# A change to a kernel

A Trainium2 kernel in raw Bass for eight cores. Each change is traced through the code before it is run; then its result is given, and at the end why.

## The inputs

From the reference program:

~~~python
kernel_name = 'mk_decoder_postln_d1_seqx_r8_7a4528'
~~~

The reference program's inputs, by name, type and shape, before any split over the cores:

~~~text
x: float32 [4, 256, 512]
ctx_4096: float32 [4, 1601, 512]
L0_attn_wq: float32 [512, 6144]
L0_attn_wkv: float32 [512, 8256]
L0_attn_wo: float32 [4096, 512]
L0_xattn_Wq: float32 [512, 512]
L0_xattn_bq: float32 [512]
L0_xattn_Wk: float32 [512, 512]
L0_xattn_bk: float32 [512]
L0_ffn_w_gate: float32 [256, 512]
L0_ffn_s_wgate: float32 [256]
L0_ffn_w_up: float32 [256, 512]
L0_ffn_s_wup: float32 [256]
L0_ffn_w_down: float32 [512, 256]
L0_ffn_s_wdown: float32 [512]
L0_ffn_inv_gate: float32 [512]
L0_ffn_inv_up: float32 [512]
L0_ffn_inv_inter: float32 [256]
~~~

## The kernel

This version passes the check below.

~~~python
from contextlib import ExitStack
import concourse.bass as bass
from concourse import mybir
ALU = mybir.AluOpType
ACT = mybir.ActivationFunctionType
F32 = mybir.dt.float32
F32R = mybir.dt.float32r
BF16 = mybir.dt.bfloat16
AX_X = mybir.AxisListType.X
CORES = 8
P = 128
B, S, D = 4, 256, 512
HALVES = CORES // B
ROWS = S // HALVES
DC = D // P
H, DH = 32, 128
PAIRS = H // 2
DQ = 192
SCALE = DQ ** -0.5
NEG = -1e30
CTX = 1601
KEY_TILES = -(-CTX // P)
KEYS = KEY_TILES * P
CHUNKS = 4
TILES_OF = [KEY_TILES // CHUNKS] * (CHUNKS - 1) + [KEY_TILES - (CHUNKS - 1) * (KEY_TILES // CHUNKS)]
FIRST_TILE = [sum(TILES_OF[:j]) for j in range(CHUNKS)]
CHUNK_AT = [P * t for t in FIRST_TILE]
VALID = [P * t for t in TILES_OF[:-1]] + [CTX - CHUNK_AT[-1]]
WIDTHS = [w + w % 2 for w in VALID]
XSCALE = D ** -0.5
FI = 256
QMAX = 127.0
MAGIC = 12582912.0
LIMIT = 10.0
EPS = 1e-5
PIECE = 1024
RAW = 8
CTX_FIRST = 3
CTX_PIECES = -(-DC * sum(WIDTHS) // PIECE)
ROW_PIECES = (KEY_TILES + 1) // 2
def stream_order():
    by_turn = [[("q", 0), ("k", 0), ("v", 0)]]
    for p in range(PAIRS):
        now = [(m, p + 1) for m in "qkv"] if p + 1 < PAIRS else [("rows", j) for j in range(3)]
        now.append(("o", p))
        if CTX_FIRST <= p < CTX_FIRST + CTX_PIECES:
            now.append(("cols", p - CTX_FIRST))
        by_turn.append(now)
    last = [("rows", j) for j in range(3, ROW_PIECES)] + [("xq", 0), ("xq", 1), ("xk", 0), ("xk", 1)]
    return by_turn, last + [("ffn", j) for j in range(3)]
BY_TURN, LAST = stream_order()
ORDER = [k for now in BY_TURN for k in now] + LAST
INDEX = {k: n for n, k in enumerate(ORDER)}
def whole(k):
    return k in (("q", 0), ("xq", 0), ("xq", 1), ("xk", 0), ("xk", 1))
def high_engine(k):
    return None if whole(k) else "dve" if k[0] == "cols" else "act"
def low_engine(k):
    return None if whole(k) else "pool" if k[0] in ("o", "cols") else "dve"
def count_on(engine_of, k):
    return sum(engine_of(j) == engine_of(k) for j in ORDER[:INDEX[k] + 1])
def width(k):
    if k == ("cols", CTX_PIECES - 1):
        return DC * sum(WIDTHS) - PIECE * (CTX_PIECES - 1)
    return D if k == ("rows", ROW_PIECES - 1) else PIECE
class Chain:
    def __init__(self, engine, semaphore):
        self.engine, self.semaphore, self.n = engine, semaphore, 0
    def step(self, ins):
        self.n += 1
        ins.then_inc(self.semaphore, 1)
    def settle(self):
        self.engine.wait_ge(self.semaphore, self.n)
def build(nc, x_cols, x_rows, mask_in, w_stream, ctx_cols, ctx_rows, xa_bq, xa_bk, ffn_rows, ident_in, out):
    ctx = ExitStack()
    with ctx:
        def sb(name, shape, dt):
            return ctx.enter_context(nc.sbuf_tensor(name, shape, dt))
        def sem(name):
            return ctx.enter_context(nc.semaphore(name))
        raw = sb("raw", [P, RAW, PIECE], F32)
        w_hi = sb("w_hi", [P, 8, PIECE], F32R)
        w_lo = sb("w_lo", [P, 8, PIECE], F32R)
        cols_w = DC * sum(WIDTHS)
        cols_hi = sb("cols_hi", [P, cols_w], F32R)
        cols_lo = sb("cols_lo", [P, cols_w], F32R)
        x_f = sb("x_f", [P, PIECE], F32)
        xt = sb("xt", [P, 2, PIECE], F32R)
        qkt = sb("qkt", [P, 2, 2, 3 * P], F32R)
        v = sb("v", [P, 2, 4 * P], F32)
        q_rows = sb("q_rows", [P, 2 * P], F32)
        prob = sb("prob", [P, 2, S], F32)
        pt = sb("pt", [P, 4 * P], F32)
        at = sb("at", [P, 2, 2 * P], F32R)
        mask = sb("mask", [P, S], F32)
        ident = sb("ident", [P, P], F32)
        x_own = sb("x_own", [P, D], F32)
        x1 = sb("x1", [P, D], F32)
        x2 = sb("x2", [P, D], F32)
        xs = sb("xs", [P, KEYS], F32)
        rows = sb("rows", [P, 4 * D + FI], F32)
        qp = sb("qp", [P, 2, DC, P], F32R)
        qit = sb("qit", [P, 2, P], F32R)
        small = sb("small", [P, 128], F32)
        zeros = sb("zeros", [P, 512], BF16)
        nbias = small[:, 0:4]
        rsum = small[:, 4:8]
        rinv = small[:, 8:12]
        bq = small[:, 12:16]
        bk = small[:, 16:20]
        mx = small[:, 20:24]
        cb = small[:, 24:25]
        xbias = small[:, 25:27]
        warm = small[:, 35:37]
        xsums = small[:, 28:32]
        xsum = small[:, 32:33]
        xinv = small[:, 33:34]
        gmax, gneg, gw, gsum = (small[:, 70 + 2 * i:72 + 2 * i] for i in range(4))
        xtop = small[:, 78:79]
        neg_magic, magic = small[:, 34:35], small[:, 38:39]
        stats = small[:, 40:52]
        mv = small[:, 52:54]
        rstd, minus_half, var = small[:, 54:55], small[:, 55:56], small[:, 68:69]
        qsc = small[:, 56:68]
        x_f4 = x_f[:, :].rearrange("p (c t) -> p c t", c=DC)
        xt4 = xt[:, :, :].rearrange("p h (c t) -> p h c t", c=DC)
        x1t = pt[:, :].rearrange("p (c t) -> p c t", c=DC)
        qt = v[:, 0, :].rearrange("p (c t) -> p c t", c=DC)
        ptx = xt[:, :, :].rearrange("p s (h n) -> p s h n", h=2)
        qt8 = qp[:, :, :, :]
        raw_f = raw[:, :, :].rearrange("p s n -> p (s n)")
        inv_x = rows[:, 0:2 * D].rearrange("p (w d) -> p w d", w=2)
        inv_i = rows[:, 2 * D:2 * D + FI]
        s_first = 2 * D + FI
        s_ffn = [rows[:, a:a + w] for a, w in ((s_first, FI), (s_first + FI, FI), (s_first + 2 * FI, D))]
        xq = raw_f[:, 0:2 * D].rearrange("p (w d) -> p w d", w=2)
        silu = raw_f[:, 3 * D:3 * D + FI]
        in_xs = raw_f[:, 3 * D + FI:4 * D]
        x_bf = raw_f[:, 4 * D:4 * D + D // 2].bitcast(BF16)
        in_bf = raw_f[:, 5 * D:5 * D + FI // 2].bitcast(BF16)
        y = raw_f[:, 6 * D:7 * D]
        bank = [ctx.enter_context(nc.psum_tensor(f"bank{i}", [P, 512], F32)) for i in range(8)]
        o_bank, qk_bank, v_bank, t_bank, pv_bank = bank[0], bank[1:3], bank[3], bank[5], bank[6]
        s_bank = [bank[4], bank[7]]
        last_pv_bank = [pv_bank, v_bank]
        q_bank = [bank[7], bank[3], bank[1], bank[2]]
        x1t_bank = [bank[5], bank[6]]
        qp_bank = [bank[4], bank[6], bank[5], bank[0]]
        cb_bank = bank[3]
        xs_bank = [bank[1], bank[2], bank[5], bank[7]]
        early_bank, late_bank = bank[0], [bank[6], bank[1]]
        xp_bank = [bank[3], bank[4]]
        gate_t_bank, up_t_bank = [bank[1], bank[6]], [bank[2], bank[0]]
        gu_bank, dn_bank = [bank[4], bank[3]], [bank[7], bank[2]]
        idle_bank = bank[5]
        landed = [sem(f"landed{i}") for i in range(RAW)]
        consts_in = sem("consts_in")
        own_cols_in = sem("own_cols_in")
        other_cols_in = sem("other_cols_in")
        first_q_in = sem("first_q_in")
        ident_set = sem("ident_in")
        warm_set = sem("warm_set")
        zeros_set = sem("zeros_set")
        scale_done = sem("scale_done")
        half_set = sem("half_set")
        var_done = sem("var_done")
        rstd_done = sem("rstd_done")
        own_in = sem("own_in")
        x_hi = sem("x_hi")
        x_lo = sem("x_lo")
        ffn_rows_in = sem("ffn_rows_in")
        hi_done = {"act": sem("hi_by_act"), "dve": sem("hi_by_dve")}
        lo_done = {"dve": sem("lo_by_dve"), "pool": sem("lo_by_pool")}
        q_mm = sem("q_mm")
        q_out = sem("q_out")
        qk_mm = sem("qk_mm")
        qk_hi = sem("qk_hi")
        qk_lo = sem("qk_lo")
        v_mm = sem("v_mm")
        v_out = sem("v_out")
        s_mm = sem("s_mm")
        masked = sem("masked")
        exped = sem("exped")
        inverted = sem("inverted")
        normed = sem("normed")
        t_mm = sem("t_mm")
        pt_out = sem("pt_out")
        pv_mm = sem("pv_mm")
        at_hi = sem("at_hi")
        at_lo = sem("at_lo")
        o_mm = sem("o_mm")
        step = sem("step")
        x1_done = sem("x1_done")
        x1t_mm = sem("x1t_mm")
        x1t_out = sem("x1t_out")
        xq_mm = sem("xq_mm")
        xq_out = sem("xq_out")
        cb_mm = sem("cb_mm")
        qp_mm = sem("qp_mm")
        qp_hi = sem("qp_hi")
        qp_lo = sem("qp_lo")
        xs_mm = sem("xs_mm")
        pad_set = sem("pad_set")
        xb_done = sem("xb_done")
        gneg_done = sem("gneg_done")
        gw_done = sem("gw_done")
        x_exp = sem("x_exp")
        xt_mm = sem("xt_mm")
        xp_hi = sem("xp_hi")
        xp_lo = sem("xp_lo")
        xpv_mm = sem("xpv_mm")
        magic_set = sem("magic_set")
        xb_cast = sem("xb_cast")
        smooth = sem("smooth")
        ffn_scaled = sem("ffn_scaled")
        quant_gate = sem("quant_gate")
        quant_up = sem("quant_up")
        gate_t_mm = sem("gate_t_mm")
        up_t_mm = sem("up_t_mm")
        gate_out = sem("gate_out")
        up_out = sem("up_out")
        gu_mm = sem("gu_mm")
        silu_done = sem("silu_done")
        qi_done = sem("qi_done")
        qi_mm = sem("qi_mm")
        qi_out = sem("qi_out")
        dn_mm = sem("dn_mm")
        y_done = sem("y_done")
        stored = sem("stored")
        def source(k):
            if k[0] == "cols":
                return ctx_cols[k[1]][:, 0:width(k)]
            if k[0] == "rows":
                return ctx_rows[k[1]][:, 0:width(k)]
            if k[0] in "qkvo":
                return w_stream[4 * k[1] + "qkvo".index(k[0])]
            return w_stream[4 * PAIRS + {"xq": 0, "xk": 2, "ffn": 4}[k[0]] + k[1]]
        Q_SLOT, K_SLOT, V_SLOT, O_SLOT = 0, 2, 4, 6
        ROWS_IN = [(K_SLOT, (qk_mm, 2 * PAIRS - 2)), (V_SLOT, (v_mm, PAIRS - 1)), (Q_SLOT, (q_mm, PAIRS - 1)),
                   (K_SLOT + 1, (qk_mm, 2 * PAIRS)), (V_SLOT + 1, (v_mm, PAIRS)), (Q_SLOT + 1, (q_mm, PAIRS)),
                   (O_SLOT, (o_mm, PAIRS - 1))]
        def w_slot(k):
            return ROWS_IN[k[1]][0] if k[0] == "rows" else {"q": Q_SLOT, "k": K_SLOT, "v": V_SLOT, "o": O_SLOT}[k[0]] + k[1] % 2
        def parts(k):
            if k[0] in ("cols", "ffn"):
                a, w = PIECE * k[1], width(k)
                return cols_hi[:, a:a + w], cols_lo[:, a:a + w]
            return tuple(w[:, w_slot(k), split_cols(k)] for w in (w_hi, w_lo))
        def split_cols(k):
            return slice(D if k == ("k", 0) else 0, width(k))
        def raw_of(k):
            return raw[:, INDEX[k] % RAW, 0:width(k)]
        def free(k):
            if k[0] == "rows":
                return ROWS_IN[k[1]][1]
            if k[0] == "ffn":
                last_column = PIECE * (k[1] + 1) - 1
                return xs_mm, sum(DC * at <= last_column for at in CHUNK_AT)
            if k[0] == "cols" or k[1] < 2:
                return None
            return {"q": (q_mm, k[1] - 1), "k": (qk_mm, 2 * (k[1] - 1)), "v": (v_mm, k[1] - 1), "o": (o_mm, k[1] - 1)}[k[0]]
        def raw_free(k):
            if k == ("k", 0):
                return qk_mm, 2
            if whole(k):
                return {"q": (q_mm, 1), "xq": (xq_mm, DC), "xk": (qp_mm, DC)}[k[0]]
            return low_count(k)
        def landing(k):
            n = INDEX[k]
            return landed[n % RAW], 16 * (n // RAW + 1)
        def high_count(k):
            return hi_done[high_engine(k)], count_on(high_engine, k)
        def low_count(k):
            return lo_done[low_engine(k)], count_on(low_engine, k)
        block = ctx.enter_context(nc.Block())
        @block.sync
        def _(sp):
            x_dram = x_cols.rearrange("p (c t) -> p c t", c=DC)
            sp.dma_start(x_f4[:, :, P:S], x_dram[:, :, P:S]).then_inc(own_cols_in, 16)
            half = PIECE // 2
            sp.dma_start(raw_of(ORDER[0])[:, 0:half], source(ORDER[0])[:, 0:half]).then_inc(first_q_in, 16)
            sp.dma_start(raw_of(ORDER[0])[:, half:PIECE], source(ORDER[0])[:, half:PIECE]).then_inc(landed[0], 16)
            sp.dma_start(x_f4[:, :, 0:P], x_dram[:, :, 0:P]).then_inc(other_cols_in, 16)
            for n, k in enumerate(ORDER):
                if n == 0:
                    continue
                if n == INDEX[("v", 0)]:
                    sp.dma_start(ident[:, :], ident_in).then_inc(ident_set, 16)
                if n == INDEX[("q", 1)]:
                    sp.dma_start(mask[:, :], mask_in).then_inc(consts_in, 16)
                    sp.dma_start(bq, xa_bq).then_inc(consts_in, 16)
                    sp.dma_start(bk, xa_bk).then_inc(consts_in, 16)
                if n == INDEX[("o", 0)]:
                    sp.dma_start(x_own[:, :], x_rows).then_inc(own_in, 16)
                if n == INDEX[("o", PAIRS // 2)]:
                    sp.dma_start(rows[:, :], ffn_rows).then_inc(ffn_rows_in, 16)
                if n >= RAW:
                    sp.wait_ge(*raw_free(ORDER[n - RAW]))
                sp.dma_start(raw_of(k), source(k)).then_inc(landed[n % RAW], 16)
            for j in range(2):
                half = slice(j * D // 2, (j + 1) * D // 2)
                sp.wait_ge(y_done, j + 1)
                sp.dma_start(out[:, half], y[:, half]).then_inc(stored, 16)
            sp.wait_ge(stored, 32)
        @block.gpsimd
        def _(pool):
            def low(k):
                hi, lo = parts(k)
                pool.wait_ge(*high_count(k))
                pool.tensor_tensor(lo, raw_of(k)[:, split_cols(k)], hi.bitcast(F32), ALU.subtract).then_inc(lo_done["pool"], 1)
            for now in BY_TURN:
                for k in now:
                    if low_engine(k) == "pool":
                        low(k)
            def deviation(n):
                pool.wait_ge(var_done, n)
                pool.tensor_tensor(rstd, var, minus_half, ALU.pow).then_inc(rstd_done, 1)
            pool.wait_ge(half_set, 1)
            deviation(1)
            deviation(2)
            pool.wait_ge(ffn_rows_in, 16)
            pool.wait_ge(xb_cast, 1)
            pool.tensor_tensor(xq[:, 1, :], x_bf, inv_x[:, 1, :], ALU.mult).then_inc(smooth, 1)
            deviation(3)
        @block.scalar
        def _(act):
            def high(k):
                act.wait_ge(*(landing(k) if k[0] != "ffn" else (ffn_scaled, k[1] + 1)))
                if free(k):
                    act.wait_ge(*free(k))
                nc.scalar.copy(parts(k)[0], raw_of(k)[:, split_cols(k)]).then_inc(hi_done["act"], 1)
            def exp_scores(p):
                for h in range(2):
                    c = 2 * (p % 2) + h
                    act.wait_ge(masked, 2 * p + h + 1)
                    nc.scalar.activation(prob[:, h, :], s_bank[h][:, 0:S], ACT.Exp, bias=nbias[:, c:c + 1],
                                         scale=-1.0, accum_out=rsum[:, c:c + 1]).then_inc(exped, 1)
            def qk_high(p, h):
                act.wait_ge(qk_mm, 2 * p + h + 1)
                nc.scalar.copy(qkt[:, 0, h, :], qk_bank[h][:, 0:3 * P]).then_inc(qk_hi, 1)
            def q_copy(p):
                act.wait_ge(q_mm, p + 1)
                nc.scalar.copy(q_rows[:, :], v_bank[:, 0:S]).then_inc(q_out, 1)
            def v_copy(p):
                act.wait_ge(v_mm, p + 1)
                nc.scalar.copy(v[:, p % 2, :], v_bank[:, :]).then_inc(v_out, 1)
            def pt_copy(p):
                act.wait_ge(t_mm, p + 1)
                nc.scalar.copy(pt[:, :], t_bank[:, :]).then_inc(pt_out, 1)
            def at_high(p):
                act.wait_ge(pv_mm, p + 1)
                nc.scalar.copy(at[:, 0, :], pv_bank[:, 0:2 * P]).then_inc(at_hi, 1)
            def at_high_last(h):
                act.wait_ge(pv_mm, PAIRS + h)
                nc.scalar.copy(at[:, 0, h * P:(h + 1) * P], last_pv_bank[h][:, 0:P]).then_inc(at_hi, 1)
            act.wait_ge(warm_set, 1)
            nc.scalar.activation(warm[:, 1:2], warm[:, 0:1], ACT.Exp)
            act.wait_ge(own_cols_in, 16)
            act.wait_ge(other_cols_in, 16)
            nc.scalar.copy(xt[:, 0, :], x_f[:, :]).then_inc(x_hi, 1)
            high(("k", 0))
            q_copy(0)
            high(("v", 0))
            for p in range(PAIRS):
                mine = [k for k in BY_TURN[p + 1] if high_engine(k) == "act"]
                if p > 0:
                    exp_scores(p - 1)
                    q_copy(p)
                if p == 1:
                    high(("o", 0))
                if p == 0:
                    qk_high(p, 0)
                    high(mine[0])
                    qk_high(p, 1)
                    high(mine[1])
                    v_copy(p)
                    high(mine[2])
                    continue
                high(mine[0])
                high(mine[1])
                qk_high(p, 0)
                high(mine[2])
                qk_high(p, 1)
                pt_copy(p - 1)
                high(mine[3])
                if p + 1 < PAIRS:
                    v_copy(p)
                    at_high(p - 1)
                else:
                    at_high(p - 1)
                    exp_scores(p)
                    v_copy(p)
            pt_copy(PAIRS - 1)
            at_high_last(0)
            at_high_last(1)
            for j in range(3, ROW_PIECES):
                high(("rows", j))
            for j in range(2):
                act.wait_ge(x1t_mm, j + 1)
                nc.scalar.copy(x1t[:, 2 * j:2 * j + 2, :].rearrange("p c t -> p (c t)"), x1t_bank[j][:, 0:S])\
                    .then_inc(x1t_out, 1)
            act.wait_ge(consts_in, 48)
            for c in range(DC):
                act.wait_ge(xq_mm, c + 1)
                nc.scalar.activation(qt[:, c, :], q_bank[c][:, 0:P], ACT.Identity, bias=bq[:, c:c + 1])\
                    .then_inc(xq_out, 1)
            for c in range(DC):
                act.wait_ge(qp_mm, c + 1)
                nc.scalar.copy(qp[:, 0, c, :], qp_bank[c][:, 0:P]).then_inc(qp_hi, 1)
            act.wait_ge(pad_set, 1)
            def exp_context(j):
                g = j // 2
                act.wait_ge(xb_done, g + 1)
                nc.scalar.activation(xs[:, CHUNK_AT[j]:CHUNK_AT[j] + VALID[j]], xs_bank[j][:, 0:VALID[j]], ACT.Exp,
                                     bias=xbias[:, g:g + 1], scale=XSCALE,
                                     accum_out=xsums[:, j:j + 1]).then_inc(x_exp, 1)
            def xp_high(j):
                act.wait_ge(xt_mm, j + 1)
                if j >= 2:
                    act.wait_ge(xpv_mm, j - 1)
                w = TILES_OF[j] * P
                nc.scalar.copy(ptx[:, j % 2, 0, 0:w], xp_bank[j % 2][:, 0:w]).then_inc(xp_hi, 1)
            high(("ffn", 0))
            high(("ffn", 1))
            exp_context(0)
            exp_context(1)
            xp_high(0)
            high(("ffn", 2))
            xp_high(1)
            exp_context(2)
            exp_context(3)
            act.wait_ge(gneg_done, 1)
            nc.scalar.activation(gw, gneg, ACT.Exp).then_inc(gw_done, 1)
            xp_high(2)
            xp_high(3)
            act.wait_ge(magic_set, 1)
            nc.scalar.activation(warm[:, 1:2], warm[:, 0:1], ACT.Silu)
            act.wait_ge(scale_done, 1)
            for j in range(2):
                half = xq[:, 0, j * S:(j + 1) * S]
                nc.scalar.activation(half, half, ACT.Identity, bias=magic, scale=qsc[:, 1:2]).then_inc(quant_gate, 1)
            for j in range(2):
                act.wait_ge(gate_t_mm, j + 1)
                nc.scalar.activation(qt8[:, 0, 2 * j:2 * j + 2, :].rearrange("p c t -> p (c t)"),
                                     gate_t_bank[j][:, 0:S], ACT.Identity, bias=neg_magic).then_inc(gate_out, 1)
            act.wait_ge(gu_mm, 1)
            nc.scalar.activation(silu, gu_bank[0][:, 0:FI], ACT.Silu, scale=qsc[:, 0:1]).then_inc(silu_done, 1)
            act.wait_ge(qi_mm, 1)
            nc.scalar.activation(qit[:, :, :].rearrange("p c t -> p (c t)"), t_bank[:, 0:2 * P], ACT.Identity,
                                 bias=neg_magic).then_inc(qi_out, 1)
        @block.vector
        def _(dve):
            ch = Chain(dve, step)
            def high(k):
                dve.wait_ge(*landing(k))
                if free(k):
                    dve.wait_ge(*free(k))
                nc.vector.tensor_copy(parts(k)[0], raw_of(k)[:, split_cols(k)]).then_inc(hi_done["dve"], 1)
            def low(k):
                hi, lo = parts(k)
                dve.wait_ge(*high_count(k))
                nc.vector.tensor_tensor(lo, raw_of(k)[:, split_cols(k)], hi.bitcast(F32), ALU.subtract).then_inc(lo_done["dve"], 1)
            def mask_scores(p):
                for h in range(2):
                    c = 2 * (p % 2) + h
                    dve.wait_ge(s_mm, 2 * p + h + 1)
                    sc = s_bank[h][:, 0:S]
                    nc.vector.tensor_tensor_reduce(sc, sc, mask[:, :], -SCALE, 3.0e38, ALU.add, ALU.min,
                                                   nbias[:, c:c + 1]).then_inc(masked, 1)
            def normalise(p):
                for h in range(2):
                    c = 2 * (p % 2) + h
                    dve.wait_ge(exped, 2 * p + h + 1)
                    nc.vector.reciprocal(rinv[:, c:c + 1], rsum[:, c:c + 1]).then_inc(inverted, 1)
                    dve.wait_ge(inverted, 2 * p + h + 1)
                    nc.vector.tensor_scalar(prob[:, h, :], prob[:, h, :], rinv[:, c:c + 1], None, ALU.mult)\
                        .then_inc(normed, 1)
            def qk_low(p, h):
                dve.wait_ge(qk_hi, 2 * p + h + 1)
                nc.vector.tensor_tensor(qkt[:, 1, h, :], qk_bank[h][:, 0:3 * P], qkt[:, 0, h, :].bitcast(F32),
                                        ALU.subtract).then_inc(qk_lo, 1)
            def at_low(p):
                dve.wait_ge(at_hi, p + 1)
                nc.vector.tensor_tensor(at[:, 1, :], pv_bank[:, 0:2 * P], at[:, 0, :].bitcast(F32),
                                        ALU.subtract).then_inc(at_lo, 1)
            nc.vector.memset(zeros[:, :], 0.0).then_inc(zeros_set, 1)
            nc.vector.memset(warm, 0.0).then_inc(warm_set, 1)
            nc.vector.memset(minus_half, -0.5).then_inc(half_set, 1)
            nc.vector.memset(neg_magic, -MAGIC)
            nc.vector.memset(magic, MAGIC).then_inc(magic_set, 1)
            nc.vector.memset(xs[:, CTX:KEYS], 0.0).then_inc(pad_set, 1)
            dve.wait_ge(x_hi, 1)
            nc.vector.tensor_tensor(xt[:, 1, :], x_f[:, :], xt[:, 0, :].bitcast(F32), ALU.subtract).then_inc(x_lo, 1)
            low(("k", 0))
            low(("v", 0))
            dve.wait_ge(consts_in, 48)
            for p in range(PAIRS):
                mine = [k for k in BY_TURN[p + 1] if low_engine(k) == "dve"]
                if p > 1:
                    mask_scores(p - 1)
                if p > 0:
                    normalise(p - 1)
                if p == 0:
                    qk_low(p, 0)
                    low(mine[0])
                    qk_low(p, 1)
                    low(mine[1])
                    mask_scores(p)
                    low(mine[2])
                    continue
                low(mine[0])
                low(mine[1])
                qk_low(p, 0)
                low(mine[2])
                qk_low(p, 1)
                for k in BY_TURN[p + 1]:
                    if high_engine(k) == "dve":
                        high(k)
                at_low(p - 1)
            mask_scores(PAIRS - 1)
            normalise(PAIRS - 1)
            for h in range(2):
                dve.wait_ge(at_hi, PAIRS + h)
                nc.vector.tensor_tensor(at[:, 1, h * P:(h + 1) * P], last_pv_bank[h][:, 0:P],
                                        at[:, 0, h * P:(h + 1) * P].bitcast(F32), ALU.subtract).then_inc(at_lo, 1)
            norms = [0]
            def scaled(dst, src):
                return nc.vector.tensor_scalar(dst, src, mv[:, 0:1], rstd, ALU.subtract, ALU.mult)
            def part_stats(j, src):
                ch.settle()
                ch.step(nc.vector.bn_stats(stats[:, 6 * j:6 * j + 6], src))
            def moments(n_parts):
                ch.settle()
                ch.step(nc.vector.bn_aggr(mv, stats[:, 0:6 * n_parts]))
                ch.settle()
                nc.vector.tensor_scalar(var, mv[:, 1:2], EPS, None, ALU.add).then_inc(var_done, 1)
                norms[0] += 1
                dve.wait_ge(rstd_done, norms[0])
            HALF_ROW = [slice(j * D // 2, (j + 1) * D // 2) for j in range(2)]
            dve.wait_ge(o_mm, PAIRS)
            part_stats(0, o_bank[:, :])
            moments(1)
            for half in HALF_ROW:
                scaled(x1[:, half], o_bank[:, half]).then_inc(x1_done, 1)
            def scale_ffn(j):
                k = ("ffn", j)
                dve.wait_ge(*landing(k))
                w = raw_of(k).rearrange("p (c d) -> p c d", c=PIECE // s_ffn[j].shape[-1])
                nc.vector.tensor_tensor(w, w, s_ffn[j].unsqueeze(1).to_broadcast(w.shape), ALU.mult)\
                    .then_inc(ffn_scaled, 1)
            for j in range(3, ROW_PIECES):
                low(("rows", j))
            dve.wait_ge(ffn_rows_in, 16)
            scale_ffn(0)
            scale_ffn(1)
            for c in range(DC):
                dve.wait_ge(qp_hi, c + 1)
                nc.vector.tensor_tensor(qp[:, 1, c, :], qp_bank[c][:, 0:P], qp[:, 0, c, :].bitcast(F32),
                                        ALU.subtract).then_inc(qp_lo, 1)
            dve.wait_ge(cb_mm, 1)
            ch.step(nc.vector.tensor_scalar(cb, cb_bank[:, 0:1], XSCALE, None, ALU.mult))
            scale_ffn(2)
            def chunk_max(j):
                dve.wait_ge(xs_mm, j + 1)
                ch.step(nc.vector.reduce_max(mx[:, j:j + 1], xs_bank[j][:, 0:VALID[j]], AX_X))
            def group_bias(g):
                ch.settle()
                ch.step(nc.vector.reduce_max(gmax[:, g:g + 1], mx[:, 2 * g:2 * g + 2], AX_X))
                ch.settle()
                ch.step(nc.vector.tensor_scalar(gmax[:, g:g + 1], gmax[:, g:g + 1], XSCALE, cb, ALU.mult, ALU.add))
                ch.settle()
                nc.vector.tensor_tensor(xbias[:, g:g + 1], cb, gmax[:, g:g + 1], ALU.subtract).then_inc(xb_done, 1)
            def xp_low(j):
                dve.wait_ge(xp_hi, j + 1)
                w = TILES_OF[j] * P
                nc.vector.tensor_tensor(ptx[:, j % 2, 1, 0:w], xp_bank[j % 2][:, 0:w],
                                        ptx[:, j % 2, 0, 0:w].bitcast(F32), ALU.subtract).then_inc(xp_lo, 1)
            chunk_max(0)
            chunk_max(1)
            group_bias(0)
            low(("ffn", 0))
            chunk_max(2)
            xp_low(0)
            low(("ffn", 1))
            chunk_max(3)
            group_bias(1)
            xp_low(1)
            dve.wait_ge(xb_done, 2)
            ch.settle()
            ch.step(nc.vector.reduce_max(xtop, gmax, AX_X))
            ch.settle()
            nc.vector.tensor_scalar(gneg, gmax, xtop, None, ALU.subtract).then_inc(gneg_done, 1)
            low(("ffn", 2))
            xp_low(2)
            xp_low(3)
            dve.wait_ge(x_exp, CHUNKS)
            for g in range(2):
                ch.step(nc.vector.reduce_sum(gsum[:, g:g + 1], xsums[:, 2 * g:2 * g + 2], AX_X))
            ch.settle()
            dve.wait_ge(gw_done, 1)
            ch.step(nc.vector.tensor_tensor(gsum, gsum, gw, ALU.mult))
            ch.settle()
            ch.step(nc.vector.reduce_sum(xsum, gsum, AX_X))
            ch.settle()
            ch.step(nc.vector.reciprocal(xinv, xsum))
            ch.settle()
            ch.step(nc.vector.tensor_scalar(gw, gw, xinv, None, ALU.mult))
            ch.settle()
            dve.wait_ge(xpv_mm, 2)
            ch.step(nc.vector.scalar_tensor_tensor(x2[:, :], early_bank[:, :], gw[:, 0:1], x1[:, :], ALU.mult, ALU.add))
            ch.settle()
            for j, half in enumerate(HALF_ROW):
                dve.wait_ge(xpv_mm, 5 + j)
                ch.step(nc.vector.scalar_tensor_tensor(x2[:, half], late_bank[j][:, 0:D // 2], gw[:, 1:2], x2[:, half],
                                                       ALU.mult, ALU.add))
                part_stats(j, x2[:, half])
            moments(2)
            scaled(x_bf, x2[:, :]).then_inc(xb_cast, 1)
            dve.wait_ge(xb_cast, 1)
            dve.wait_ge(ffn_rows_in, 16)
            ch.step(nc.vector.tensor_tensor(xq[:, 0, :], x_bf, inv_x[:, 0, :], ALU.mult))
            def scale_of(x_, k):
                scale, recip, amax = qsc[:, 2 * k:2 * k + 1], qsc[:, 2 * k + 1:2 * k + 2], qsc[:, 6 + k:7 + k]
                ch.settle()
                ch.step(nc.vector.tensor_reduce(amax, x_, AX_X, ALU.max, apply_absolute_value=True))
                ch.settle()
                ch.step(nc.vector.tensor_scalar(scale, amax, 1.0 / QMAX, 1e-8, ALU.mult, ALU.max))
                ch.settle()
                return nc.vector.reciprocal(recip, scale)
            def quantise(x_, k):
                return nc.vector.tensor_scalar(x_, x_, qsc[:, 2 * k + 1:2 * k + 2], MAGIC, ALU.mult, ALU.add)
            scale_of(xq[:, 0, :], 0).then_inc(scale_done, 1)
            dve.wait_ge(smooth, 1)
            ch.step(scale_of(xq[:, 1, :], 1))
            ch.settle()
            for half in HALF_ROW:
                quantise(xq[:, 1, half], 1).then_inc(quant_up, 1)
            for j in range(2):
                dve.wait_ge(up_t_mm, j + 1)
                nc.vector.tensor_scalar(qt8[:, 1, 2 * j:2 * j + 2, :].rearrange("p c t -> p (c t)"),
                                        up_t_bank[j][:, 0:S], -MAGIC, None, ALU.add).then_inc(up_out, 1)
            ch.step(scaled(x2[:, :], x2[:, :]))
            dve.wait_ge(gu_mm, 2)
            dve.wait_ge(silu_done, 1)
            ch.step(nc.vector.scalar_tensor_tensor(silu, gu_bank[1][:, 0:FI], qsc[:, 2:3], silu, ALU.mult, ALU.mult))
            ch.settle()
            ch.step(nc.vector.tensor_scalar(in_bf, silu, LIMIT, -LIMIT, ALU.min, ALU.max))
            ch.settle()
            ch.step(nc.vector.tensor_tensor(in_xs, in_bf, inv_i, ALU.mult))
            ch.settle()
            ch.step(scale_of(in_xs, 2))
            ch.settle()
            quantise(in_xs, 2).then_inc(qi_done, 1)
            for j, half in enumerate(HALF_ROW):
                dve.wait_ge(dn_mm, j + 1)
                ch.step(nc.vector.scalar_tensor_tensor(y[:, half], dn_bank[j][:, 0:D // 2], qsc[:, 4:5], x2[:, half],
                                                       ALU.mult, ALU.add))
                part_stats(j, y[:, half])
            moments(2)
            for half in HALF_ROW:
                scaled(y[:, half], y[:, half]).then_inc(y_done, 1)
        @block.tensor
        def _(pe):
            def three(out_, lhs, rhs, steps, start=True, stop=True):
                n, k = 3 * len(steps), 0
                for st in steps:
                    for a, b in ((0, 0), (0, 1), (1, 0)):
                        ins = nc.tensor.matmul(out_, lhs(a, st), rhs(b, st), start=start and k == 0,
                                               stop=stop and k == n - 1)
                        k += 1
                return ins
            def exact(out_, lhs, rhs, steps):
                for st in steps:
                    ins = nc.tensor.matmul(out_, lhs(st), rhs(st), start=st == 0, stop=st == len(steps) - 1)
                return ins
            def keep_clock(n):
                for _ in range(n):
                    nc.tensor.matmul(idle_bank[:, :], zeros[:, 0:P], zeros[:, :], start=True, stop=True)
            w_parts = (w_hi, w_lo)
            def q_project(p):
                if p == 0:
                    w = raw_of(("q", 0))
                    pe.wait_ge(own_cols_in, 16)
                    for c in range(DC):
                        if c % 2 == 0:
                            pe.wait_ge(*((first_q_in, 16) if c == 0 else landing(("q", 0))))
                        ins = nc.tensor.matmul(v_bank[:, 0:S], x_f4[:, c, P:2 * P], w[:, c * S:(c + 1) * S],
                                               start=c == 0, stop=c == DC - 1)
                    ins.then_inc(q_mm, 1)
                else:
                    slot = w_slot(("q", p))
                    pe.wait_ge(*low_count(("q", p)))
                    pe.wait_ge(v_out, p)
                    three(v_bank[:, 0:S], lambda a, c: xt4[:, a, c, P:2 * P],
                          lambda b, c: w_parts[b][:, slot, c * S:(c + 1) * S], range(DC)).then_inc(q_mm, 1)
            def k_project(p, h):
                slot = w_slot(("k", p))
                if p > 0:
                    pe.wait_ge(qk_lo, 2 * (p - 1) + h + 1)
                if p == 0 and h == 0:
                    pe.wait_ge(*landing(("k", 0)))
                    pe.wait_ge(other_cols_in, 16)
                    w = raw_of(("k", 0))
                    exact(qk_bank[0][:, P:3 * P], lambda c: w[:, c * P:(c + 1) * P], lambda c: x_f4[:, c, :], range(DC))
                    pe.wait_ge(ident_set, 16)
                else:
                    pe.wait_ge(*low_count(("k", p)))
                    if p == 0:
                        pe.wait_ge(x_lo, 1)
                    three(qk_bank[h][:, P:3 * P], lambda a, c: w_parts[a][:, slot, h * D + c * P:h * D + (c + 1) * P],
                          lambda b, c: xt4[:, b, c, :], range(DC))
                if h == 0:
                    pe.wait_ge(q_out, p + 1)
                nc.tensor.transpose(qk_bank[h][:, 0:P], q_rows[:, h * P:(h + 1) * P], ident[:, :]).then_inc(qk_mm, 1)
            def v_project(p, r):
                slot = w_slot(("v", p))
                if r == 0:
                    pe.wait_ge(*low_count(("v", p)))
                    if p > 0:
                        pe.wait_ge(v_out, p)
                ins = three(v_bank[:, r * S:(r + 1) * S], lambda a, c: xt4[:, a, c, r * P:(r + 1) * P],
                            lambda b, c: w_parts[b][:, slot, c * S:(c + 1) * S], range(DC))
                if r == 1:
                    ins.then_inc(v_mm, 1)
            def scores(p):
                for h in range(2):
                    pe.wait_ge(qk_lo, 2 * p + h + 1)
                    if p > 0:
                        pe.wait_ge(exped, 2 * (p - 1) + h + 1)
                    three(s_bank[h][:, 0:S], lambda a, _: qkt[:, a, h, 0:P], lambda b, _: qkt[:, b, h, P:3 * P],
                          [0]).then_inc(s_mm, 1)
            def transpose_p(p):
                if p > 0:
                    pe.wait_ge(pt_out, p)
                for h in range(2):
                    pe.wait_ge(normed, 2 * p + h + 1)
                    for r in range(2):
                        ins = nc.tensor.transpose(t_bank[:, (2 * h + r) * P:(2 * h + r + 1) * P],
                                                  prob[:, h, r * P:(r + 1) * P], ident[:, :])
                ins.then_inc(t_mm, 1)
            def attend_head(p, h, out_):
                return exact(out_, lambda r: v[:, p % 2, r * S + h * P:r * S + (h + 1) * P],
                             lambda r: pt[:, (2 * h + r) * P:(2 * h + r + 1) * P], range(2))
            def attend(p):
                pe.wait_ge(v_out, p + 1)
                pe.wait_ge(pt_out, p + 1)
                if p > 0:
                    pe.wait_ge(at_lo, p)
                for h in range(2):
                    ins = attend_head(p, h, pv_bank[:, h * P:(h + 1) * P])
                ins.then_inc(pv_mm, 1)
            def output_head(p, h, stop=False):
                slot = w_slot(("o", p))
                if h == 0:
                    pe.wait_ge(*low_count(("o", p)))
                    pe.wait_ge(at_lo, p + 1)
                return three(o_bank[:, :], lambda a, _: at[:, a, h * P:(h + 1) * P],
                             lambda b, _: w_parts[b][:, slot, h * D:(h + 1) * D], [0], start=False, stop=stop)
            def output(p):
                output_head(p, 0)
                output_head(p, 1).then_inc(o_mm, 1)
            def output_last():
                slot = w_slot(("o", PAIRS - 1))
                pe.wait_ge(*low_count(("o", PAIRS - 1)))
                for h in range(2):
                    for part, (a, b) in enumerate(((0, 0), (0, 1), (1, 0))):
                        if part != 1:
                            pe.wait_ge((at_hi, at_lo)[a], PAIRS + h)
                        ins = nc.tensor.matmul(o_bank[:, :], at[:, a, h * P:(h + 1) * P],
                                               w_parts[b][:, slot, h * D:(h + 1) * D], start=False,
                                               stop=h == 1 and part == 2)
                ins.then_inc(o_mm, 1)
            pe.wait_ge(zeros_set, 1)
            keep_clock(8)
            for p in range(PAIRS):
                q_project(p)
                if p == 2:
                    pe.wait_ge(own_in, 16)
                    nc.tensor.matmul(o_bank[:, :], ident[:, :], x_own[:, :], start=True, stop=False)
                if p > 1:
                    output(p - 2)
                k_project(p, 0)
                k_project(p, 1)
                if p > 0:
                    transpose_p(p - 1)
                v_project(p, 0)
                if p + 1 == PAIRS:
                    attend(p - 1)
                    scores(p)
                v_project(p, 1)
                if 0 < p < PAIRS - 1:
                    attend(p - 1)
                if p + 1 < PAIRS:
                    scores(p)
            output_head(PAIRS - 2, 0)
            transpose_p(PAIRS - 1)
            output_head(PAIRS - 2, 1).then_inc(o_mm, 1)
            pe.wait_ge(v_out, PAIRS)
            pe.wait_ge(pt_out, PAIRS)
            for h in range(2):
                attend_head(PAIRS - 1, h, last_pv_bank[h][:, 0:P]).then_inc(pv_mm, 1)
            output_last()
            keep_clock(8)
            for j in range(2):
                pe.wait_ge(x1_done, j + 1)
                for i in range(2):
                    c = 2 * j + i
                    ins = nc.tensor.transpose(x1t_bank[j][:, i * P:(i + 1) * P], x1[:, c * P:(c + 1) * P], ident[:, :])
                ins.then_inc(x1t_mm, 1)
            def by_halves(banks, name, operand, ready, done):
                for j in range(2):
                    pe.wait_ge(*ready(j))
                    for c in range(DC):
                        for k in (2 * j, 2 * j + 1):
                            a = (k % 2) * D + c * P
                            ins = nc.tensor.matmul(banks[c][:, 0:P], raw_of((name, j))[:, a:a + P], operand[:, k, :],
                                                   start=k == 0, stop=k == DC - 1)
                        if j == 1:
                            ins.then_inc(done, 1)
            for j in range(2):
                pe.wait_ge(*landing(("xq", j)))
            by_halves(q_bank, "xq", x1t, lambda j: (x1t_out, j + 1), xq_mm)
            for j in range(2):
                pe.wait_ge(*landing(("xk", j)))
            by_halves(qp_bank, "xk", qt, lambda j: (xq_out, 2 * j + 2), qp_mm)
            exact(cb_bank[:, 0:1], lambda k: qt[:, k, :], lambda k: bk[:, k:k + 1], range(DC)).then_inc(cb_mm, 1)
            def context_scores(j):
                base = DC * CHUNK_AT[j]
                pe.wait_ge(*low_count(("cols", (base + DC * WIDTHS[j] - 1) // PIECE)))
                for k in range(DC):
                    if j == 0:
                        pe.wait_ge(qp_lo, k + 1)
                    ins = three(xs_bank[j][:, 0:WIDTHS[j]], lambda a, _: qp[:, a, k, :],
                                lambda b, _: (cols_hi, cols_lo)[b][:, base + k * WIDTHS[j]:
                                                                   base + (k + 1) * WIDTHS[j]],
                                [0], start=k == 0, stop=k == DC - 1)
                ins.then_inc(xs_mm, 1)
            def transpose_context(j):
                pe.wait_ge(x_exp, j + 1)
                if j >= 2:
                    pe.wait_ge(xp_lo, j - 1)
                for i in range(TILES_OF[j]):
                    ins = nc.tensor.transpose(xp_bank[j % 2][:, i * P:(i + 1) * P],
                                              xs[:, (FIRST_TILE[j] + i) * P:(FIRST_TILE[j] + i + 1) * P], ident[:, :])
                ins.then_inc(xt_mm, 1)
            def attend_context(j, out_, cols):
                pe.wait_ge(xp_lo, j + 1)
                for i in range(TILES_OF[j]):
                    tile = FIRST_TILE[j] + i
                    k = ("rows", tile // 2)
                    pe.wait_ge(*low_count(k))
                    at_ = (tile % 2) * D + cols.start
                    ins = three(out_, lambda a, _: ptx[:, j % 2, a, i * P:(i + 1) * P],
                                lambda b, _: w_parts[b][:, w_slot(k), at_:at_ + cols.stop - cols.start], [0],
                                start=j % 2 == 0 and i == 0, stop=j % 2 == 1 and i == TILES_OF[j] - 1)
                ins.then_inc(xpv_mm, 1)
            context_scores(0)
            context_scores(1)
            context_scores(2)
            transpose_context(0)
            context_scores(3)
            transpose_context(1)
            attend_context(0, early_bank[:, :], slice(0, D))
            transpose_context(2)
            attend_context(1, early_bank[:, :], slice(0, D))
            transpose_context(3)
            for j in (2, 3):
                for half in range(2):
                    attend_context(j, late_bank[half][:, 0:D // 2], slice(half * D // 2, (half + 1) * D // 2))
            keep_clock(23)
            pe.wait_ge(*low_count(("ffn", 1)))
            def transpose_quantised(w, j, ready, banks, done):
                pe.wait_ge(ready, j + 1)
                for i in range(2):
                    c = 2 * j + i
                    ins = nc.tensor.transpose(banks[j][:, i * P:(i + 1) * P], xq[:, w, c * P:(c + 1) * P], ident[:, :])
                ins.then_inc(done, 1)
            def project_quantised(w, j, ready):
                pe.wait_ge(ready, j + 1)
                for c in (2 * j, 2 * j + 1):
                    for part in range(2):
                        a = w * PIECE + c * FI
                        ins = nc.tensor.matmul(gu_bank[w][:, 0:FI], qt8[:, w, c, :],
                                               (cols_hi, cols_lo)[part][:, a:a + FI],
                                               start=c == 0 and part == 0, stop=c == DC - 1 and part == 1)
                if j == 1:
                    ins.then_inc(gu_mm, 1)
            for j in range(2):
                transpose_quantised(0, j, quant_gate, gate_t_bank, gate_t_mm)
            project_quantised(0, 0, gate_out)
            transpose_quantised(1, 0, quant_up, up_t_bank, up_t_mm)
            project_quantised(0, 1, gate_out)
            transpose_quantised(1, 1, quant_up, up_t_bank, up_t_mm)
            for j in range(2):
                project_quantised(1, j, up_out)
            keep_clock(10)
            pe.wait_ge(*low_count(("ffn", 2)))
            pe.wait_ge(qi_done, 1)
            for c in range(2):
                ins = nc.tensor.transpose(t_bank[:, c * P:(c + 1) * P], in_xs[:, c * P:(c + 1) * P], ident[:, :])
            ins.then_inc(qi_mm, 1)
            pe.wait_ge(qi_out, 1)
            for j in range(2):
                for c in range(2):
                    for part in range(2):
                        a = 2 * PIECE + c * D + j * D // 2
                        ins = nc.tensor.matmul(dn_bank[j][:, 0:D // 2], qit[:, c, :],
                                               (cols_hi, cols_lo)[part][:, a:a + D // 2],
                                               start=c == 0 and part == 0, stop=c == 1 and part == 1)
                ins.then_inc(dn_mm, 1)
_ARGS = ["x_cols", "x_rows", "mask_in", "w_stream", "ctx_cols", "ctx_rows", "xa_bq", "xa_bk", "ffn_rows", "ident_in"]
def kernel(x, ctx_4096, L0_attn_wq, L0_attn_wkv, L0_attn_wo, L0_xattn_Wq, L0_xattn_bq, L0_xattn_Wk, L0_xattn_bk,
           L0_ffn_w_gate, L0_ffn_s_wgate, L0_ffn_w_up, L0_ffn_s_wup, L0_ffn_w_down, L0_ffn_s_wdown,
           L0_ffn_inv_gate, L0_ffn_inv_up, L0_ffn_inv_inter):
    import numpy as np
    import concourse.bacc as bacc
    from concourse.bass_utils import run_bass_kernel_spmd
    def tiles(a):
        a = np.asarray(a)
        return np.ascontiguousarray(a.reshape(-1, P, a.shape[-1]).transpose(1, 0, 2)).reshape(P, -1)
    wq = np.asarray(L0_attn_wq).reshape(D, H, DQ)[:, :, :DH]
    wkv = np.asarray(L0_attn_wkv)
    wk = wkv[:, :H * DH].reshape(D, H, DH)
    wv = wkv[:, H * DH:2 * H * DH].reshape(D, PAIRS, 2 * DH)
    wo = np.asarray(L0_attn_wo).reshape(PAIRS, 2 * DH, D)
    w_stream = np.empty((4 * PAIRS + 7, P, PIECE), np.float32)
    for p in range(PAIRS):
        w_stream[4 * p] = tiles(wq[:, 2 * p:2 * p + 2].reshape(D, 2 * DH))
        w_stream[4 * p + 1] = np.concatenate([tiles(wk[:, 2 * p + h]) for h in range(2)], 1)
        w_stream[4 * p + 2] = tiles(wv[:, p])
        w_stream[4 * p + 3] = tiles(wo[p])
    w_stream[4 * PAIRS:4 * PAIRS + 2] = tiles(np.asarray(L0_xattn_Wq).T).reshape(P, 2, PIECE).transpose(1, 0, 2)
    w_stream[4 * PAIRS + 2:4 * PAIRS + 4] = tiles(L0_xattn_Wk).reshape(P, 2, PIECE).transpose(1, 0, 2)
    for n, w in enumerate((L0_ffn_w_gate, L0_ffn_w_up, L0_ffn_w_down)):
        w_stream[4 * PAIRS + 4 + n] = tiles(np.asarray(w).T)
    x_all, c_all = np.asarray(x), np.asarray(ctx_4096)
    rows = np.concatenate([np.asarray(a) for a in (L0_ffn_inv_gate, L0_ffn_inv_up, L0_ffn_inv_inter, L0_ffn_s_wgate,
                                                   L0_ffn_s_wup, L0_ffn_s_wdown)])
    shared = {
        "w_stream": w_stream,
        "xa_bq": np.ascontiguousarray(np.asarray(L0_xattn_bq).reshape(DC, P).T),
        "xa_bk": np.ascontiguousarray(np.asarray(L0_xattn_bk).reshape(DC, P).T),
        "ffn_rows": np.ascontiguousarray(np.broadcast_to(rows, (P, rows.size))),
        "ident_in": np.eye(P, dtype=np.float32),
    }
    in_maps = []
    for core in range(CORES):
        b, half = divmod(core, HALVES)
        own = x_all[b, half * ROWS:(half + 1) * ROWS]
        other = x_all[b, (1 - half) * ROWS:(2 - half) * ROWS]
        mask = np.zeros((P, S), np.float32)
        mask[:, :P] = 0.0 if half else NEG
        mask[:, P:][~np.tri(P, dtype=bool)] = NEG
        cols = np.zeros((P, CTX_PIECES * PIECE), np.float32)
        for j in range(CHUNKS):
            part = np.zeros((D, WIDTHS[j]), np.float32)
            part[:, :VALID[j]] = c_all[b, CHUNK_AT[j]:CHUNK_AT[j] + VALID[j]].T
            cols[:, DC * CHUNK_AT[j]:DC * (CHUNK_AT[j] + WIDTHS[j])] = tiles(part)
        cols = cols.reshape(P, CTX_PIECES, PIECE).transpose(1, 0, 2)
        ctx_pad = np.zeros((2 * ROW_PIECES * P, D), np.float32)
        ctx_pad[:CTX] = c_all[b]
        ctx_rows = ctx_pad.reshape(ROW_PIECES, 2, P, D).transpose(0, 2, 1, 3).reshape(-1, P, PIECE)
        in_maps.append({
            "x_cols": tiles(np.concatenate([other, own]).T),
            "x_rows": np.ascontiguousarray(own),
            "mask_in": mask,
            "ctx_cols": np.ascontiguousarray(cols),
            "ctx_rows": np.ascontiguousarray(ctx_rows),
            **shared,
        })
    nc = bacc.Bacc("TRN2", target_bir_lowering=False, num_devices=CORES)
    args = [nc.dram_tensor(n, in_maps[0][n].shape, mybir.dt.from_np(in_maps[0][n].dtype), kind="ExternalInput").ap()
            for n in _ARGS]
    out = nc.dram_tensor("out", [P, D], F32, kind="ExternalOutput").ap()
    build(nc, *args, out)
    got = run_bass_kernel_spmd(nc, in_maps, core_ids=list(range(CORES))).results
    return np.concatenate([np.asarray(g["out"]) for g in got]).reshape(B, S, D)
~~~

## The check

Each version is built for the chip and then run in the instruction-level simulator with its race detector on. The run must end, and the outputs must be finite and agree with the reference within bounds. A version can fail by a data race, a semaphore race, a deadlock, NaN or inf, wrong values, a read of memory that it has not written, or a refusal by the build. The simulator fills memory that was never written with NaN and refuses most reads of bytes that still belong to an earlier tile.

## Change 1, to the kernel above

~~~diff
--- before.py
+++ after.py
@@ -290,9 +290,8 @@
                     sp.dma_start(mask[:, :], mask_in).then_inc(consts_in, 16)
                     sp.dma_start(bq, xa_bq).then_inc(consts_in, 16)
                     sp.dma_start(bk, xa_bk).then_inc(consts_in, 16)
-                if n == INDEX[("o", 0)]:
+                if n == INDEX[("o", PAIRS // 2)]:
                     sp.dma_start(x_own[:, :], x_rows).then_inc(own_in, 16)
-                if n == INDEX[("o", PAIRS // 2)]:
                     sp.dma_start(rows[:, :], ffn_rows).then_inc(ffn_rows_in, 16)
                 if n >= RAW:
                     sp.wait_ge(*raw_free(ORDER[n - RAW]))
@@ -537,9 +536,10 @@
                 norms[0] += 1
                 dve.wait_ge(rstd_done, norms[0])
             HALF_ROW = [slice(j * D // 2, (j + 1) * D // 2) for j in range(2)]
-            dve.wait_ge(o_mm, PAIRS)
-            part_stats(0, o_bank[:, :])
-            moments(1)
+            for j, half in enumerate(HALF_ROW):
+                dve.wait_ge(o_mm, PAIRS + j)
+                part_stats(j, o_bank[:, half])
+            moments(2)
             for half in HALF_ROW:
                 scaled(x1[:, half], o_bank[:, half]).then_inc(x1_done, 1)
             def scale_ffn(j):
@@ -749,34 +749,32 @@
                 for h in range(2):
                     ins = attend_head(p, h, pv_bank[:, h * P:(h + 1) * P])
                 ins.then_inc(pv_mm, 1)
-            def output_head(p, h, stop=False):
+            def output_head(p, h):
                 slot = w_slot(("o", p))
                 if h == 0:
                     pe.wait_ge(*low_count(("o", p)))
                     pe.wait_ge(at_lo, p + 1)
                 return three(o_bank[:, :], lambda a, _: at[:, a, h * P:(h + 1) * P],
-                             lambda b, _: w_parts[b][:, slot, h * D:(h + 1) * D], [0], start=False, stop=stop)
+                             lambda b, _: w_parts[b][:, slot, h * D:(h + 1) * D], [0], start=p == 0 and h == 0, stop=False)
             def output(p):
                 output_head(p, 0)
                 output_head(p, 1).then_inc(o_mm, 1)
             def output_last():
                 slot = w_slot(("o", PAIRS - 1))
                 pe.wait_ge(*low_count(("o", PAIRS - 1)))
-                for h in range(2):
+                for h, cols in ((0, slice(0, D)), (1, slice(0, D // 2)), (1, slice(D // 2, D))):
                     for part, (a, b) in enumerate(((0, 0), (0, 1), (1, 0))):
-                        if part != 1:
+                        if part != 1 and cols.start == 0:
                             pe.wait_ge((at_hi, at_lo)[a], PAIRS + h)
-                        ins = nc.tensor.matmul(o_bank[:, :], at[:, a, h * P:(h + 1) * P],
-                                               w_parts[b][:, slot, h * D:(h + 1) * D], start=False,
-                                               stop=h == 1 and part == 2)
-                ins.then_inc(o_mm, 1)
+                        ins = nc.tensor.matmul(o_bank[:, cols], at[:, a, h * P:(h + 1) * P],
+                                               w_parts[b][:, slot, h * D + cols.start:h * D + cols.stop], start=False,
+                                               stop=cols.stop == D and h == 1 and part == 2)
+                    if h == 1:
+                        ins.then_inc(o_mm, 1)
             pe.wait_ge(zeros_set, 1)
             keep_clock(8)
             for p in range(PAIRS):
                 q_project(p)
-                if p == 2:
-                    pe.wait_ge(own_in, 16)
-                    nc.tensor.matmul(o_bank[:, :], ident[:, :], x_own[:, :], start=True, stop=False)
                 if p > 1:
                     output(p - 2)
                 k_project(p, 0)
@@ -793,6 +791,8 @@
                 if p + 1 < PAIRS:
                     scores(p)
             output_head(PAIRS - 2, 0)
+            pe.wait_ge(own_in, 16)
+            nc.tensor.matmul(o_bank[:, :], ident[:, :], x_own[:, :], start=False, stop=False)
             transpose_p(PAIRS - 1)
             output_head(PAIRS - 2, 1).then_inc(o_mm, 1)
             pe.wait_ge(v_out, PAIRS)
~~~

### Trace

1. The diff, hunk by hunk.
 - Sync queue: the load of `x_own` (`own_in`) moves from `n == INDEX[("o", 0)]` to `n == INDEX[("o", PAIRS // 2)]`, beside the `rows` load.
 - Vector queue: one `bn_stats` over `o_bank[:, :]` after `o_mm` 16 becomes two over 256 columns each, after `o_mm` 16 and 17. `moments(1)` becomes `moments(2)`.
 - Tensor queue, `output_head`: `start=p == 0 and h == 0, stop=False`, and the `stop` parameter goes.
 - Tensor queue, `output_last`: three passes, (h=0, columns 0:512), (h=1, 0:256), (h=1, 256:512), with one `o_mm` increment after each h=1 pass.
 - Tensor queue: the identity matmul of `x_own` into `o_bank` leaves `p == 2` and lands after `output_head(PAIRS - 2, 0)`, with `start=False`. `wait_ge(own_in, 16)` moves with it.

2. The `x_own` load. Its only reader in the kernel is the identity matmul, and that still sits behind `pe.wait_ge(own_in, 16)`. One DMA increments `own_in` by 16, so the wait means that all of it has landed. Could the later issue point cause a cycle? Stream item ("o", 8) belongs to turn 8, and the sync queue reaches it as raw slots are freed by the split work of earlier turns. None of that split work waits on the moved matmul, which comes after turn 15 on the tensor queue. `x_own` has its own buffer, so nothing overwrites it. There is no cycle here.

3. The start of accumulation in `o_bank` (bank 0). The first write is now `output(0)`, called at p=2. `output_head(0, 0)` calls `three(..., start=True, stop=False)`, and inside it `start and k == 0` puts the flag on the first of three matmuls only. That matmul writes all 512 columns and 128 partitions. `output_head(0, 1)` has start false and adds. For p=1 to 14 start is false as well. The Trainium skill's PSUM page says that a first matmul with the flag clears the written bits of the bank and overwrites, and that later ones accumulate. `early_bank`, `qp_bank[3]` and `up_t_bank[1]` also name bank 0, but all are written after the `x1` phase. The sum is properly started.

4. The moved identity matmul. Between `output_head(14, 0)` and `output_head(14, 1)` it adds ident.T @ x_own, which is x_own, to every column with start=False. The bits are set from step 3, so it accumulates once. Operands are fp32 SBUF `[128,128]` and `[128,512]`, the same as before; the output is one bank. Addition order changes the rounding only.

5. Counts of `o_mm`. `output(p - 2)` runs for p=2 to 15, covering 0 to 13: 14 increments. `output_head(14, 1)` gives 15. `output_last` gives 16 after (h=1, 0:256) and 17 after (h=1, 256:512). The vector waits are 16 and 17. Other waiters are `free(("o", k))` at k−1, at most 14, and `ROWS_IN[6]` at `PAIRS - 1` = 15. Each count comes from the tensor queue alone, and those up to 15 retain their meaning, so none of these other waits is met early by a different increment.

6. `output_last` operands. Pass 1: slices `at[:, a, 0:128]` and weights `[0:512]`. Pass 2: weights `[512:768]` into columns 0:256. Pass 3: weights `[768:1024]` into columns 256:512. The waits under `part != 1 and cols.start == 0` are `at_hi` 16 and `at_lo` 16 for h=0, then `at_hi` 17 and `at_lo` 17 for pass 2. Pass 3 skips them, but follows pass 2 on the same queue and those semaphores never fall. Every column gets its three products for each head, so the arithmetic is right.

7. The statistics. `part_stats(0)` fills `stats[:, 0:6]` and `part_stats(1)` fills `stats[:, 6:12]`; `moments(2)` aggregates 12 columns. Both parts have 256 elements, and x2 and y use this same form. `part_stats` begins with `ch.settle()`, and `bn_aggr` settles after the second. `var_done` is still raised once, so `deviation(1)` on the pool is matched.

8. What runs beside `part_stats(0, o_bank[:, 0:256])`? The vector engine is released by `dve.wait_ge(o_mm, 16)`, which completes with the last matmul of pass 2. On the tensor queue the next instructions are the three matmuls of pass 3, writing `o_bank[:, 256:512]`. Between the `then_inc` of pass 2 and those matmuls there is no wait: `cols.start` is 256, so `pe.wait_ge` is not executed. Nothing makes pass 3 wait for the vector read, and the vector read waits for 16, not 17.

9. Are disjoint columns enough? `o_bank` is a single `[P, 512]` F32 tensor, 2048 bytes a partition, which is exactly one bank, and both accesses cover all 128 partitions, hence all four quadrants. The Trainium skill's PSUM page states that a TensorE write and a VectorE access to one bank and quadrant collide even on disjoint columns, that the hardware does not arbitrate, and that the read can return wrong data. Its rule is to guard by bank and quadrant, not by address.

10. Could timing keep them apart? Pass 3 is queued straight behind pass 2 with operands already available, and streams three times 256 columns. The vector read starts once the increment arrives, and its chain `settle` is on earlier steps only. At this point the vector engine has little left: its last prior work is the `at_lo` subtraction for h=1, which pass 2 itself needed. So the read begins about when pass 3 is running, and no semaphore orders them in either direction. Elsewhere halves that are meant to overlap have separate banks: `dn_bank`, `late_bank`, `last_pv_bank`, `x1t_bank`. The split here stays inside one bank.

11. The second read, `o_bank[:, 256:512]` after 17, and the `scaled` reads after it follow all of pass 3. `keep_clock(8)` then writes `idle_bank`, bank 5, a different bank. These do not collide.

12. Weighing. Values, counts, starts and the moved load all hold. The one fault is the unordered vector read of bank 0 against pass 3 of the tensor engine. It exists on every schedule as a missing order, and the actual overlap is likely. The forecast is a data race reported as a PSUM bank conflict at the first `bn_stats` of the `x1` normalisation; the remaining doubt is whether the detector tracks banks or only bytes.

Verdict before the run: it fails with a data race (chance of passing: 10 in 100).

### Result

The version failed with a data race.

~~~text
PsumBankConflict: PSUM bank conflict (core 0): DVE READ(bank0) and the earlier PE WRITE(bank0) both use PSUM bank 0, partitions 0-31, and nothing orders them: the earlier instruction is PE instruction #1308 and engine DVE is only synchronized with PE instructions through #1305.
Prior Instruction I-3041 :  PE Matmult out=[dt.float32@bank0_set+256:[[512, 128], [1, 256]]] in=[dt.float32r@w_hi_set+7936:[[8192, 128], [1, 256]], dt.float32r@at_set+384:[[512, 128], [1, 128]]] start_tensor_calc=False stop_tensor_calc=True tile_size=(128, 128) tile_position=(0, 0)  update:S[o_mm]++1
Current Instruction I-1235 : DVE BNStats wait:S[step]>=0 out=[dt.float32@small_set+40:[[128, 128], [1, 6]]] in=[dt.float32@bank0_set:[[512, 128], [1, 256]]]  update:S[step]++1
~~~

## Trying a fix

Step 8 found it: DVE BNStats, synchronized through PE #1305 by `o_mm` 16, reads `bank0`, where PE #1308, the stop matmul of pass 3, writes columns from 256. Both reads need `o_mm` 17; no bank is free throughout the accumulation for a second half.

~~~diff
--- before.py
+++ after.py
@@ -537,6 +537,6 @@
                 dve.wait_ge(rstd_done, norms[0])
             HALF_ROW = [slice(j * D // 2, (j + 1) * D // 2) for j in range(2)]
+            dve.wait_ge(o_mm, PAIRS + 1)
             for j, half in enumerate(HALF_ROW):
-                dve.wait_ge(o_mm, PAIRS + j)
                 part_stats(j, o_bank[:, half])
             moments(2)
~~~

The 17th increment follows the last matmul of pass 3, so both `bn_stats` reads and the later `scaled` reads come after every write of the accumulation in `bank0`. The tensor queue raises `o_mm` exactly 17 times and pass 3 needs nothing from these reads, so no deadlock arises. The remaining risk is how the simulator treats columns 0:256, whose last matmul has `stop` false. That seems smaller than the fault cured. Chance of passing: 88 in 100.

The patched version passed the check.

The run confirms that the raised wait orders both reads after pass 3, and that `stop` false on columns 0:256 is accepted; the patched version was not run on a chip. The patch cures the fault. It gives up the overlap of the first `bn_stats` with pass 3, so the split into halves no longer serves one. Rejoining the h=1 passes in `output_last`, with one increment and a wait for 16, would also mend it.

## Why change 1 failed

The rule that decides the case is the Trainium skill's on its PSUM page: guard by bank and quadrant, not by address. Before the change, `output_last` raised `o_mm` once, after its last matmul, and one `dve.wait_ge(o_mm, PAIRS)` put every read behind it. A chip would likely be harmed: the skill page reports the collision error and wrong read data for such overlaps.

The trace in hindsight. The forecast was right, by the right cause. Steps 8 and 9 decided it. The doubt in step 12, banks or bytes, is settled: the checker tracks banks. The patched version keeps the moved `x_own` load, the identity matmul with `start=False` and the start at `output_head(0, 0)`, so steps 2 to 4 hold in the simulator. It also keeps the three passes and the two statistics of steps 6 and 7. The timing in step 10 was an estimate and no run measured it.

To carry over. When a change splits a matmul's output into column ranges and signals each range separately, check whether the ranges share a PSUM bank and quadrant: if they do, an early reader of the finished columns on another engine needs ordering against the writes still queued for the others.
